# A change to a kernel

A Trainium2 kernel in raw Bass. Each change is traced through the code before it is run; then its result is given, and at the end why.

## The inputs

From the reference program:

~~~python
kernel_name = 'mk_metaformer_d2_conv_nchw512_r4_cc1b7e'
~~~

The reference program's inputs, by name, type and shape:

~~~text
x: float32 [2, 128, 64, 64]
L0_conv_w1: float32 [128, 1, 64, 1]
L0_conv_w2: float32 [128, 1, 1, 64]
L0_conv_g1: float32 [128]
L0_conv_b1: float32 [128]
L0_conv_g2: float32 [128]
L0_conv_b2: float32 [128]
L0_conv_lw1: float32 [256, 128]
L0_conv_lb1: float32 [256]
L0_conv_lw2: float32 [128, 256]
L0_conv_lb2: float32 [128]
L0_ffn_Wr: float32 [8, 128]
L0_ffn_br: float32 [8]
L0_ffn_W1: float32 [8, 128, 512]
L0_ffn_b1: float32 [8, 512]
L0_ffn_W2: float32 [8, 512, 128]
L0_ffn_b2: float32 [8, 128]
L1_conv_w1: float32 [8, 128]
L1_conv_b1: float32 [8]
L1_conv_w2: float32 [128, 8]
L1_conv_b2: float32 [128]
L1_ffn_gate_w: float32 [128, 8]
L1_ffn_gate_b: float32 [8]
L1_ffn_w1: float32 [8, 128, 512]
L1_ffn_b1: float32 [8, 512]
L1_ffn_w2: float32 [8, 512, 128]
L1_ffn_b2: float32 [8, 128]
~~~

## The kernel

This version passes the check below. Parts that the changes do not touch are left out, as marked.

~~~python
from contextlib import ExitStack
import numpy as np
import concourse.bass as bass
from concourse import mybir
ALU = mybir.AluOpType
ACT = mybir.ActivationFunctionType
AX = mybir.AxisListType
F32 = mybir.dt.float32
BF16 = mybir.dt.bfloat16
I32 = mybir.dt.int32
U32 = mybir.dt.uint32
P = 128
IMAGES, SIDE = 2, 64
TOKENS = SIDE * SIDE
BLOCKS = TOKENS // P
GROUP = 4
GROUPS = BLOCKS // GROUP
EXPERTS, CHOICES, HIDDEN = 8, 2, 512
CHUNKS = HIDDEN // P
PAIRS = CHOICES * TOKENS
SLOTS = 256
HALVES = SLOTS // P
FULL = -((EXPERTS * P - PAIRS) // SLOTS)
SPLIT = -((2 * FULL - (PAIRS - EXPERTS) // P - EXPERTS) // HALVES)
TILES = FULL + SPLIT
LOADS = FULL + SPLIT * HALVES
EMPTY = 2 * PAIRS
RING = 4
W_RING = 6
QUARTERS = 4
KERNELS = 7
BANDS = 3
SHARED = SIDE * 3 // 4
UNITS = 4
# ... lines 35 to 43 stand in the diff
AFTER_UP, AFTER_DOWN = 0.3, 0.6
def mixing(b, read, state, norm, route, slots, rows, invert):
    u = 2 + b
    steps = [(read, "outputs", b, 0, 1, 2, 3)]
    steps += [(state[q], "mix_state", b, q) for q in range(QUARTERS)]
    steps += [(norm, "mix_norm", b, *range(QUARTERS)), (norm, "mix_score", b), (norm + AFTER_UP, "mix_score_out", b)]
    for half in range(2):
# ... lines 51 to 59 left out
    mixing(0, read=3, state=(6, 7, 7.6, 8), norm=11, route=(28.6, 29.3), slots=32, rows=(31, 32.6, 33, 34),
           invert=(35.6, 36.6, 37, 38)),
    mixing(1, read=0, state=(2, 2.6, 3, 4), norm=5, route=(23.6, 24.3), slots=26.6, rows=(26, 27, 27.6, 28),
           invert=(29, 30, 30.6, 31)),
# ... lines 64 to 66 left out
class Count:
    def __init__(self, sem, eng):
        self.sem, self.eng, self.n = sem, eng, 0
    def step(self, ins=None):
        self.n += 1
        if ins is not None:
            ins.then_inc(self.sem, 1)
    def wait(self, back=0):
# ... lines 75 to 79 left out
        self.first, self.last = run[0] * TILES, (run[-1] + 1) * TILES - 1
    def at(self, d=0):
# ... lines 82 to 95 left out
        unit, at = self.at(d)
# ... lines 97 to 106 left out
        if round(at, 1) in between:
# ... lines 108 to 110 left out
        step(Tile(unit, j), lambda part, j=j: insert(j + part))
# ... lines 112 to 117 left out
def plan(u, **work):
    found = {}
    for at, name, *args in WHEN[u]:
        if name in work:
            at = round(at, 1)
# ... lines 123 to 129 stand in the diff
        def ps(name, shape, dt=F32):
            return ctx.enter_context(nc.psum_tensor(name, shape, dt))
        def sem(name):
            return ctx.enter_context(nc.semaphore(name))
        xn_rows = [nc.dram_tensor(f"xn_rows{u}", [TOKENS, P], F32).ap() for u in range(UNITS)]
        y_rows = [nc.dram_tensor(f"y_rows{u}", [PAIRS, P], F32).ap() for u in range(UNITS)]
        state = [sb(f"state{b}", [P, TOKENS]) for b in range(IMAGES)]
        tok = [sb(f"tok{b}", [P, BLOCKS, P]) for b in range(IMAGES)]
        work = [sb(f"work{i}", [P, TOKENS]) for i in range(3)]
        tok_flat = [t[:].rearrange("p t c -> p (t c)") for t in tok]
        work_tok = [w[:].rearrange("p (t c) -> p t c", t=BLOCKS) for w in work]
        ident = sb("ident", [P, P])
        ones = sb("ones", [P, P], BF16)
        before = sb("before", [P, P], BF16)
# ... lines 144 to 146 left out
        unit_step = sb("unit_step", [P, 2 * EXPERTS])
# ... lines 148 to 153 left out
        par_e = sb("par_e", [EXPERTS, ROWS])
        router_b = par[:, 0:2 * EXPERTS].rearrange("p (l e) -> p l e", l=2)
        mix_w1T = par[:, 2 * EXPERTS:3 * EXPERTS]
# ... lines 157 to 163 stand in the diff
        mean = sb("mean", [P, BLOCKS])
# ... lines 165 to 178 stand in the diff
        za = sb("za", [P, BLOCKS, EXPERTS])
        zb = sb("zb", [P, BLOCKS, EXPERTS])
        prob = sb("prob", [P, BLOCKS, EXPERTS])
# ... lines 182 to 188 left out
        seats = sb("seats", [P, 3, 2 * EXPERTS])
        seat_thr = sb("seat_thr", [P, 2, EXPERTS])
        n_tiles_i = sb("n_tiles_i", [P, EXPERTS], I32)
# ... lines 192 to 204 stand in the diff
        tile_expert = [sb(f"tile_expert{i}", [P, LOADS], I32) for i in range(2)]
        tile_rows = [sb(f"tile_rows{i}", [P, TILES, 2, HALVES], U32) for i in range(2)]
        gap_parts = sb("gap_parts", [P, GROUPS])
# ... lines 208 to 217 left out
        def one_hots(u, k):
# ... lines 219 to 222 left out
            return (lanes[:, 0:P * BLOCKS // 2].bitcast(BF16).rearrange("p (g q t) -> p g q t", g=GROUPS, t=GROUP),
                    blocks[:, 0:TILES * HALVES * BLOCKS].bitcast(BF16)
                    .rearrange("p (g a q t) -> p g a q t", a=2, g=GROUPS, t=GROUP))
        xT_ps = ps("xT_ps", [P, 512])
        h_ps = [ps(f"h_ps{i}", [P, 2, SLOTS]) for i in range(2)]
        yT_ps = ps("yT_ps", [P, 512])
        yr_ps = ps("yr_ps", [P, 4, P])
# ... lines 230 to 236 stand in the diff
        s_freed = [sem(f"turn_bank{i}_freed") for i in range(2)]
        s_acc = sem("acc_bank_filled")
        s_acc_free = sem("acc_bank_freed")
        s_ready = sem("vector_result_for_tensor")
        s_ln_odd = sem("odd_group_normalised_by_scalar")
        s_ln = sem("normalised_group_for_tensor")
        s_state = sem("state_for_tensor")
# ... lines 244 to 251 stand in the diff
        s_rows = sem("tile_rows_ready")
        s_hot = sem("one_hots_ready")
        s_hot_used = sem("one_hots_used")
# ... lines 255 to 265 left out
        s_buf = sem("work_buffers_free")
        s_y_in = [[sem(f"outputs{u}_piece{q}_loaded") for q in range(GROUPS if u == UNITS - 1 else QUARTERS)]
# ... lines 268 to 276 stand in the diff
            return GROUPS if u == UNITS - 1 else QUARTERS
        def piece(u, q):
            return slice(q * BLOCKS // pieces(u), (q + 1) * BLOCKS // pieces(u))
        def combined(u):
            return IMAGES * GROUPS // 2 + 2 * IMAGES * GROUPS + (u - IMAGES) * GROUPS
        def groups_of(*quarters):
            return [g for q in quarters for g in range(q * GROUPS // QUARTERS, (q + 1) * GROUPS // QUARTERS)]
        def banks_read(eng, n):
            for i in range(2):
                eng.wait_ge(s_freed[i], (n + 1 - i) // 2 + 1)
        block = ctx.enter_context(nc.Block())
        @block.sync
        def _(sp):
            loads = [0]
            def load_weights(upto):
                while loads[0] < upto:
                    n = loads[0]
                    unit, i = divmod(n, LOADS)
                    layer, b = divmod(unit, IMAGES)
                    if i == 0:
                        sp.wait_ge(s_experts, unit + 1)
                    if n >= W_RING:
                        sp.wait_ge(s_y_sb, tile_of_load(n - W_RING) + 1)
# ... lines 300 to 304 left out
            def store_normalised(u):
                for q in range(QUARTERS):
                    sp.wait_ge(s_xn, u * QUARTERS + q + 1)
                    sp.dma_start(xn_rows[u].rearrange("(p t) c -> p t c", t=BLOCKS)[:, quarter(q), :],
                                 work_tok[0][:, quarter(q), :]).then_inc(s_xn_st[u], 16)
            def load_outputs(u, *quarters):
                if quarters[0] == 0:
                    last = Tile(u, TILES - 1)
                    for d in range(RING):
                        sp.wait_ge(s_scat[last.slot(RING, -d)], last.landed(-d, HALVES))
                    sp.wait_ge(s_buf, u + 1)
# ... lines 316 to 320 left out
            def store_image(b):
                u = UNITS - IMAGES + b
                for q in range(pieces(u)):
                    sp.wait_ge(s_ln, combined(u) + (q + 1) * GROUPS // pieces(u))
                    sp.dma_start(out[b][:, piece(u, q), :], tok[b][:, piece(u, q), :]).then_inc(s_done, 16)
            def weights(u):
                end = LOADS * (next(r[-1] for r in RUNS if u in r) + 1)
                def step(t, mid):
# ... lines 329 to 342 stand in the diff
            sp.wait_ge(s_done, 16 * sum(pieces(u) for u in range(UNITS - IMAGES, UNITS)))
        @block.gpsimd
        def _(pool):
            big = dict(allow_small_or_imprecise_dtypes=True)
            pool.memset(ident[:], 0.0).then_inc(s_const, 1)
            pool.wait_ge(s_const, 1)
# ... lines 349 to 361 stand in the diff
            pool.iota(seat_no[:, 0:FULL], [[HALVES, FULL]], base=0, channel_multiplier=0, **big).then_inc(s_const, 1)
            pool.iota(seat_no[:, FULL:LOADS], [[1, LOADS - FULL]], base=HALVES * FULL, channel_multiplier=0, **big) \
                .then_inc(s_const, 1)
            pool.memset(unit_step[:], 1.0).then_inc(s_const, 1)
            pool.iota(row_hi[:], [[TOKENS, CHOICES]], base=0, channel_multiplier=BLOCKS, **big).then_inc(s_const, 1)
# ... lines 367 to 381 stand in the diff
                if t.old(d - RING):
                    pool.wait_ge(s_xt_ps, t.done(d - RING))
                for h in range(HALVES):
                    pool.indirect_dma_start(xg[:, s, h, :], None, xn_rows[unit],
                                            bass.IndirectOffsetOnAxis(ap=tile_rows[unit % 2][:, at, 0, h:h + 1], axis=0)) \
# ... lines 387 to 396 left out
            for u in range(UNITS):
                if begins_run(u):
                    pool.wait_ge(s_rows, u + 1)
                    pool.wait_ge(s_xn_st[u], 16 * QUARTERS)
                    for d in range(G_AHEAD):
                        gather(Tile(u, 0), d)
                def step(t, mid):
                    if t.has(G_AHEAD):
                        if t.at(G_AHEAD) == (u + 1, 0):
                            pool.wait_ge(s_rows, u + 2)
                            pool.wait_ge(s_xn_st[u + 1], 16 * QUARTERS)
                        gather(t, G_AHEAD)
                    if t.has(-2):
                        scatter(t, -2)
                tile_steps(u, step, plan(u))
        @block.scalar
        def _(act):
            turned = Count(s_turned, act)
            def next_bank():
                s = turned.n % 2
                turned.step()
                turned.wait()
                return s, turn_ps[:, s, :]
            def to_tokens(b, *parts):
                for g in [g for part in parts for g in range(part * GROUPS // 2, (part + 1) * GROUPS // 2)]:
                    s, bank = next_bank()
                    act.activation(tok[b][:, g * GROUP:(g + 1) * GROUP, :], bank.rearrange("p (t c) -> p t c", t=GROUP),
                                   ACT.Copy).then_inc(s_freed[s], 1)
            def copy_group(dst, g, sums=None):
                s, bank = next_bank()
                more = {} if sums is None else dict(accum_out=sums[:, g:g + 1])
                act.activation(dst[:, g * 512:(g + 1) * 512], bank, ACT.Copy, **more).then_inc(s_freed[s], 1)
# ... lines 429 to 436 left out
            def activate(t):
# ... lines 438 to 442 left out
                for c in range(CHUNKS):
                    if c % 2 == 0:
                        act.wait_ge(s_h_ps, t.done(0, 2, c // 2 + 1))
                    for h, cols in columns(t):
                        ins = act.activation(hT[:, s, c, cols], h_ps[c // 2][:, c % 2, cols], func,
                                             bias=expert[:, t.load(h) % W_RING, BIAS + c:BIAS + c + 1])
                    if c % 2:
                        ins.then_inc(s_h_sb, 1)
            def copy_y(t, d):
# ... lines 452 to 455 left out
                for h, cols in columns(t, d):
                    ins = act.activation(yT[:, s, cols], yT_ps[:, cols], ACT.Identity,
                                         bias=expert[:, t.load(h, d) % W_RING, EXPERT - 1:EXPERT])
                ins.then_inc(s_y_sb, 1)
# ... lines 460 to 465 left out
            def route_exp(u):
                act.wait_ge(s_exp_in, 2 + u)
                act.activation(prob[:], za[:], ACT.Exp).then_inc(s_exp, 1)
                turned.n += 2
            def route_turn(u, *parts):
                to_tokens(u % IMAGES, *parts)
            def route_rows(u, *parts):
# ... lines 473 to 479 stand in the diff
                                             bias=shift[:, t:t + 1], scale=rstd[:, t:t + 1])
                    ins.then_inc(s_xn, 1)
            def mix_state(b, *parts):
                to_channels(state[b], *parts)
            def mix_norm(b, *parts):
                to_channels(work[1], *parts, sums=gap_parts)
            def mix_score(b):
                turned.n += 2
            def last_products():
                u = UNITS - 1
                for q in range(pieces(u)):
                    act.wait_ge(s_y_in[u][q], 16 * CHOICES)
                    for t in range(BLOCKS)[piece(u, q)]:
                        ins = act.activation(work_tok[CHOICES][:, t, :], work_tok[CHOICES][:, t, :], ACT.Copy,
                                             scale=share[u % IMAGES][:, CHOICES - 1, t:t + 1])
                    ins.then_inc(s_shared, 1)
            def tiles(u):
                if begins_run(u):
                    copy_x(Tile(u, 0), 0)
                def step(t, mid):
                    if t.has(1):
                        copy_x(t, 1)
                    if t.has(0):
                        activate(t)
                    mid(AFTER_UP)
                    if t.has(-1):
                        copy_y(t, -1)
                    mid(AFTER_DOWN)
                    if t.has(-2):
# ... lines 509 to 532 stand in the diff
            for u in range(UNITS):
                tiles(u)
            last_products()
            assert turned.n == BANKS
        @block.tensor
        def _(pe):
            used = [0]
            def use():
                n = used[0]
                used[0] += 1
                pe.wait_ge(s_freed[n % 2], n // 2 + 1)
                return turn_ps[:, n % 2, :]
            def turn_blocks(source, group, to_tokens=True):
                bank = use()
                for k in range(GROUP):
                    t = group * GROUP + k
                    mm = pe.transpose(bank[:, k * P:(k + 1) * P], source(t), ident[:])
                mm.then_inc(s_turned, 1)
            def channel(b):
                return lambda t: state[b][:, t * P:(t + 1) * P]
# ... lines 553 to 557 left out
            def route_products(u, *parts):
                layer, b = divmod(u, IMAGES)
                if parts[0] == 0:
                    pe.wait_ge(s_acc_free, 2 * u + 1)
                for t in [t for part in parts for t in range(part * BLOCKS // 2, (part + 1) * BLOCKS // 2)]:
                    mm = pe.matmul(acc_ps[:, t * EXPERTS:(t + 1) * EXPERTS], channel(b)(t), routerT[:, layer, :],
                                   start=True, stop=True)
                if parts[-1] == 1:
                    mm.then_inc(s_acc, 1)
            def route_slots(u):
                wait_ready()
                for lhs in (before, ones):
                    bank = use()
                    pe.matmul(bank[:, 0:EXPERTS * BLOCKS], lhs[:], chosen_any[:].rearrange("p e t -> p (e t)"),
                              start=True, stop=True).then_inc(s_turned, 1)
            def route_invert(u, k, half):
                pe.wait_ge(s_acc_free, 2 * u + 2)
                n = TILES * HALVES
                pe.wait_ge(s_hot, (u * CHOICES + k) * 2 + half + 1)
                hot_lane, hot_block = one_hots(u, k)
                for t in range(half * HALF, (half + 1) * HALF):
                    mm = pe.matmul(acc_ps[:, 0:2 * n], hot_lane[:, t // GROUP, :, t % GROUP],
# ... lines 580 to 582 left out
                mm.then_inc(s_hot_used, 1)
            ready = [0]
            def wait_ready():
                ready[0] += 1
                pe.wait_ge(s_ready, ready[0])
            def turn_x(t, d):
# ... lines 589 to 593 left out
                mm.then_inc(s_xt_ps, 1)
            def up(t):
# ... lines 596 to 598 left out
                for c in range(CHUNKS):
# ... lines 600 to 604 left out
                    if c % 2:
                        mm.then_inc(s_h_ps, 1)
            def down(t, d):
# ... lines 608 to 610 left out
                for h, cols in columns(t, d):
                    for c in range(CHUNKS):
                        if c % 2 == 0 and h == 0:
                            pe.wait_ge(s_h_sb, t.done(d, 2, c // 2 + 1))
                        mm = pe.matmul(yT_ps[:, cols], expert[:, t.load(h, d) % W_RING, HIDDEN + c * P:HIDDEN + (c + 1) * P],
                                       hT[:, s, c, cols], start=(c == 0), stop=(c == CHUNKS - 1))
                mm.then_inc(s_y_ps, 1)
            def turn_y(t, d):
# ... lines 619 to 622 left out
                for h in range(HALVES):
                    mm = pe.transpose(yr_ps[:, h, :], yT[:, s, h * P:(h + 1) * P], ident[:])
                mm.then_inc(s_yr_ps, 1)
# ... lines 626 to 629 left out
            def mix_score(b):
                wait_ready()
                bank = use()
                pe.matmul(bank[0:EXPERTS, 0:1], mix_w1T, gap[:], start=True, stop=True).then_inc(s_turned, 1)
            def mix_score_out(b):
                wait_ready()
                bank = use()
                pe.matmul(bank[:, 0:1], mix_w2T, mix_h[:], start=True, stop=True).then_inc(s_turned, 1)
            def tiles(u):
                if begins_run(u):
                    turn_x(Tile(u, 0), 0)
                def step(t, mid):
                    if t.has(1):
                        turn_x(t, 1)
                    if t.has(0):
                        up(t)
                    mid(AFTER_UP)
                    if t.has(-1):
                        down(t, -1)
                    mid(AFTER_DOWN)
                    if t.has(-2):
                        turn_y(t, -2)
# ... lines 652 to 656 left out
            def turn_back(source, groups=range(GROUPS)):
                for g in groups:
                    ln[0] += 1
# ... lines 660 to 670 stand in the diff
                        pe.wait_ge(s_ln_odd, (b * GROUPS + g + 1) // 2)
                    else:
                        ln[0] += 1
                        pe.wait_ge(s_ln, ln[0])
# ... lines 675 to 711 stand in the diff
            for k in range(CHOICES):
                for half in range(2):
                    route_invert(0, k, half)
            for u in range(UNITS):
                tiles(u)
        @block.vector
        def _(dve):
            own = Count(s_own, dve)
            groups = Count(s_ln, dve)
            turned = Count(s_turned, dve)
            def op(ins):
                own.step(ins)
                own.wait()
            def read():
                bank = turned.n % 2
                turned.step()
                turned.wait()
                return turn_ps[:, bank, :]
            def rsqrt(v, y, tmp):
                op(dve.tensor_scalar(tmp.bitcast(I32), v.bitcast(I32), 1, None, ALU.logical_shift_right))
                op(dve.tensor_scalar(y.bitcast(I32), tmp.bitcast(I32), -1.0, float(0x5F3759DF), ALU.mult, ALU.add))
                for _ in range(3):
                    op(dve.tensor_tensor(tmp, y, y, ALU.mult))
                    op(dve.scalar_tensor_tensor(tmp, tmp, -0.5, v, ALU.mult, ALU.mult))
                    op(dve.scalar_tensor_tensor(y, tmp, 1.5, y, ALU.add, ALU.mult))
            def moments(st, n, m, v, tmp, eps):
                op(dve.tensor_tensor(tmp, st[:, :, 1], st[:, :, 4], ALU.subtract))
                op(dve.tensor_tensor(m, st[:, :, 1], st[:, :, 4], ALU.add))
                op(dve.tensor_scalar(m, m, 0.5, None, ALU.mult))
                op(dve.scalar_tensor_tensor(tmp, tmp, 0.25, tmp, ALU.mult, ALU.mult))
                op(dve.tensor_tensor(v, st[:, :, 2], st[:, :, 5], ALU.add))
                op(dve.scalar_tensor_tensor(v, v, 1.0 / (2 * n), tmp, ALU.mult, ALU.add))
                op(dve.tensor_scalar(v, v, eps, None, ALU.add))
            def token_stats(eps, to=rstd):
                moments(stats[:], P // 2, mean[:], var[:], tmp_s[:], eps)
                rsqrt(var[:], to[:], tmp_s[:])
            def set_shift(to=shift, scale=rstd):
                op(dve.scalar_tensor_tensor(to[:], mean[:], -1.0, scale[:], ALU.mult, ALU.mult))
                dve.sem_inc(s_stats, 1)
            def to_tokens(b):
                for g in range(GROUPS):
                    s = turned.n % 2
                    turned.step()
                    dve.wait_ge(s_freed[s], (turned.n - 1) // 2 + 2)
                    for t in range(g * GROUP, (g + 1) * GROUP):
                        ins = dve.bn_stats(stats[:, t, :], tok[b][:, t, :])
                op(ins)
# ... lines 759 to 761 left out
            def normalise(src, dst):
                for g in range(GROUPS):
                    for t in range(g * GROUP, (g + 1) * GROUP):
                        ins = dve.tensor_scalar(dst[:, t, :], src[:, t, :], mean[:, t:t + 1], rstd[:, t:t + 1],
                                                ALU.subtract, ALU.mult)
                    groups.step(ins)
            def bc(ap, shape):
                return ap.to_broadcast(shape)
# ... lines 770 to 784 stand in the diff
                op(dve.tensor_scalar(router_sum[:], router_sum[:], -1.0 / P, None, ALU.mult))
                dve.tensor_scalar(router[:, 0, :], router[:, 0, :], router_sum[:, 0:1], None, ALU.add)
# ... lines 787 to 810 stand in the diff
            rsqrt(var[:, 0:2], rstd[:, 0:2], tmp_s[:, 0:2])
            op(dve.tensor_tensor(line_mul[:], gamma, rstd[:, 0:2], ALU.mult))
            op(dve.tensor_tensor(line_add[:], mean[:, 0:2], line_mul[:], ALU.mult))
            op(dve.tensor_tensor(line_add[:], beta, line_add[:], ALU.subtract))
            for k in range(2):
                line = lines[:, k, :, :].rearrange("p b s -> p (b s)")
# ... lines 817 to 854 stand in the diff
                op(dve.tensor_tensor(chosen[:, k, :, :].rearrange("p e t -> p t e"), zb[:],
                                     bc(top[:, 1, :].unsqueeze(2), [P, BLOCKS, EXPERTS]), ALU.is_equal))
            def route(u):
                layer, b = divmod(u, IMAGES)
# ... lines 859 to 862 left out
                if u:
                    dve.wait_ge(s_xn, u * QUARTERS)
# ... lines 865 to 869 left out
                dve.sem_inc(s_acc_free, 1)
# ... lines 871 to 873 left out
                dve.sem_inc(s_exp_in, 1)
                op(dve.scalar_tensor_tensor(zb[:], za[:], 0.0, ranks, ALU.is_ge, ALU.mult))
                one_hot(0)
                first = chosen[:, 0, :, :].rearrange("p e t -> p t e")
# ... lines 878 to 882 left out
                dve.tensor_tensor(chosen_any[:], chosen[:, 0, :, :], chosen[:, 1, :, :], ALU.add).then_inc(s_ready, 1)
                bank = read()
                op(dve.tensor_copy(prefix[:].rearrange("p e t -> p (e t)"), bank[:, 0:EXPERTS * BLOCKS]))
                dve.sem_inc(s_freed[(turned.n - 1) % 2], 1)
                bank = read()
                op(dve.tensor_copy(total[:].rearrange("p e t -> p (e t)"), bank[:, 0:EXPERTS * BLOCKS]))
                dve.sem_inc(s_freed[(turned.n - 1) % 2], 1)
# ... lines 890 to 912 left out
                def tile_experts():
# ... lines 914 to 923 left out
                    dve.sem_inc(s_experts, 1)
# ... lines 925 to 950 left out
                if layer:
                    dve.sem_inc(s_buf, 1)
# ... lines 953 to 975 left out
                if u == 1:
                    dve.wait_ge(s_xn_st[0], 16 * QUARTERS)
                    for q in range(QUARTERS):
# ... lines 979 to 981 left out
                        ins.then_inc(s_xn, 1)
            def combine(u):
# ... lines 984 to 999 left out
                groups.wait()
            def mix(b):
# ... lines 1002 to 1004 left out
                dve.wait_ge(s_xn_st[1 + b], 16 * QUARTERS)
# ... lines 1006 to 1010 left out
                dve.tensor_scalar(gap[:], gap[:], 1.0 / TOKENS, None, ALU.mult).then_inc(s_ready, 1)
# ... lines 1012 to 1021 left out
                def grow_down(low=0, high=SIDE, n=BANDS):
                    for r in bands(max(low, 1), min(high, last), n):
                        ins = dve.tensor_tensor(pool_in[:, r, :], across[:, r.start - 1:r.stop - 1, :],
                                                across[:, r.start + 1:r.stop + 1, :], ALU.max)
                    rows = slice(0 if low == 0 else last, SIDE if high == SIDE else 1, last)
                    inner = slice(1 if low == 0 else edge, last if high == SIDE else 2, edge - 1)
                    op(dve.tensor_copy(pool_in[:, rows, :], across[:, inner, :]))
                def with_centre(to):
                    for r in bands(0, SIDE):
                        ins = dve.tensor_tensor(to[:, r, :], across[:, r, :], pool_in[:, r, :], ALU.max)
                    op(ins)
                def add_weighted(k, low=0, high=SIDE, n=BANDS):
                    for r in bands(low, high, n):
                        part = slice(r.start * SIDE, r.stop * SIDE)
                        ins = dve.scalar_tensor_tensor(state[b][:, part], work[1][:, part], mix_hot[:, 0, k:k + 1],
# ... lines 1037 to 1040 left out
                dve.sem_inc(s_freed[(turned.n - 1) % 2], 1)
                dve.sem_inc(s_ready, 1)
# ... lines 1043 to 1045 left out
                dve.sem_inc(s_freed[(turned.n - 1) % 2], 1)
# ... lines 1047 to 1065 left out
                half = SIDE // 2
                for low, high in ((0, half), (half, SIDE)):
                    grow_across(low + (low > 0), high + (high < SIDE), 2)
# ... lines 1069 to 1075 stand in the diff
                combine(b)
                mix(b)
                route(2 + b)
            for b in range(IMAGES):
                combine(2 + b)
                if b == 0:
                    dve.sem_inc(s_buf, 1)
LAYERS = [("L0_ffn_W1", "L0_ffn_b1", "L0_ffn_W2", "L0_ffn_b2"), ("L1_ffn_w1", "L1_ffn_b1", "L1_ffn_w2", "L1_ffn_b2")]
def laid_out(inputs):
    a = {name: np.asarray(value, dtype=np.float32) for name, value in inputs.items()}
    chunked = (EXPERTS, CHUNKS, P)
    experts = np.stack([np.concatenate(
        [a[w1],
# ... lines 1089 to 1103 stand in the diff
    nc = bacc.Bacc("TRN2", target_bir_lowering=False, num_devices=1)
    arrays, args = {}, {}
    for name, a in laid_out(inputs).items():
        a = np.ascontiguousarray(a)
# ... lines 1108 to 1110 left out
    build(nc, out=out, **args)
# ... lines 1112 to 1114 left out
~~~

## The check

Each version is built for the chip and then run in the instruction-level simulator with its race detector on. The run must end, and the outputs must be finite and agree with the reference within bounds. A version can fail by a data race, a semaphore race, a deadlock, NaN or inf, wrong values, a read of memory that it has not written, or a refusal by the build. The simulator fills memory that was never written with NaN and refuses most reads of bytes that still belong to an earlier tile.

## Change 1, to the kernel above

~~~diff
--- before.py
+++ after.py
@@ -35,9 +35,9 @@
 HALF = BLOCKS // 2
 BIAS = 2 * HIDDEN
 EXPERT = BIAS + CHUNKS + 1
-FIRST = 5 * P + 7
+FIRST = 7 * P + 6
 LATER = 3 * EXPERTS + 1
-ROWS = 3 * P + 1
+ROWS = 4 * P + 1
 W_AHEAD = 4
 G_AHEAD = 4
 RUNS = [(0, 1), (2, 3)]
@@ -123,7 +123,7 @@
             before = found.get(at)
             found[at] = (lambda before=before, f=work[name], args=args: (before and before(), f(*args)))
     return found
-def build(nc, x, experts, first, later, rows, out):
+def build(nc, x, x_tokens, experts, first, later, rows, out):
     with ExitStack() as ctx:
         def sb(name, shape, dt=F32):
             return ctx.enter_context(nc.sbuf_tensor(name, shape, dt))
@@ -157,7 +157,8 @@
         mix_b2 = par[:, 3 * EXPERTS:LATER]
         router = par_e[:, 0:2 * P].rearrange("e (l c) -> e l c", l=2)
         mix_w2T = par_e[:, 2 * P:3 * P]
-        mix_b1 = par_e[:, 3 * P:ROWS]
+        mix_b1 = par_e[:, 3 * P:3 * P + 1]
+        gate_b2 = par_e[0:1, 3 * P + 1:ROWS]
         router_sum = sb("router_sum", [EXPERTS, 2])
         routerT = sb("routerT", [P, 2, EXPERTS])
         stats = sb("stats", [P, BLOCKS, 6])
@@ -165,14 +166,14 @@
         rstd = sb("rstd", [P, BLOCKS])
         var = sb("var", [P, BLOCKS])
         shift = sb("shift", [P, BLOCKS])
-        first_shift = [shift, sb("shift1", [P, BLOCKS])]
-        first_rstd = [rstd, sb("rstd1", [P, BLOCKS])]
         tmp_s = sb("tmp_s", [P, BLOCKS])
         line_mul = sb("line_mul", [P, 2])
         line_add = sb("line_add", [P, 2])
         dots = sb("dots", [P, IMAGES])
-        gates = sb("gates", [P, 5, IMAGES])
-        soft = sb("soft", [IMAGES, 3, P])
+        gate = sb("gate", [P, IMAGES])
+        half_no = sb("half_no", [P, IMAGES])
+        dots_in = sb("dots_in", [P, IMAGES, IMAGES])
+        soft = sb("soft", [IMAGES, 2, P])
         soft_s = sb("soft_s", [IMAGES, 4])
         hid = sb("hid", [P, 2, IMAGES])
         z = sb("z", [P, BLOCKS, EXPERTS])
@@ -192,13 +193,15 @@
         place = sb("place", [P, CHOICES, BLOCKS])
         place_i = sb("place_i", [P, 3, CHOICES, BLOCKS], I32)
         shared = sb("shared", [P, P * BLOCKS // 2])
-        lw1T, lw2T = [shared[:, i * 2 * P:(i + 1) * 2 * P].rearrange("p (a j) -> p a j", a=2) for i in range(2)]
-        conv_w = shared[:, 4 * P:5 * P].rearrange("p (k s) -> p k s", k=2)
-        gamma, beta, lb1 = [shared[:, 5 * P + 2 * i:5 * P + 2 * i + 2] for i in range(3)]
-        lb2 = shared[:, 5 * P + 6:5 * P + 7]
-        spread = shared[:, 8 * P:12 * P].rearrange("p (a b j) -> p a b j", a=IMAGES, b=IMAGES)
+        lw1 = shared[:, 0:4 * P].rearrange("p (k j) -> p k j", k=IMAGES)
+        lw2T = shared[:, 4 * P:6 * P].rearrange("p (a c) -> p a c", a=2)
+        conv_w = shared[:, 6 * P:7 * P].rearrange("p (k s) -> p k s", k=2)
+        gamma, beta, lb1 = [shared[:, 7 * P + 2 * i:7 * P + 2 * i + 2] for i in range(3)]
         lines = shared[:, 12 * P:14 * P].rearrange("p (k b s) -> p k b s", k=2, b=IMAGES)
         hot_blocks = sb("hot_blocks", [P, TILES * HALVES * BLOCKS])
+        first_stats = hot_blocks[:, 0:12 * BLOCKS].rearrange("p (t s) -> p t s", s=6)
+        first_mean, first_var, first_tmp, first_rstd, first_shift = [
+            hot_blocks[:, (12 + 2 * i) * BLOCKS:(14 + 2 * i) * BLOCKS] for i in range(5)]
         place_b = sb("place_b", [P, 2, CHOICES, BLOCKS], BF16)
         tile_e = sb("tile_e", [P, 2, LOADS])
         rows_f = sb("rows_f", [P, 2, TILES * HALVES])
@@ -230,7 +233,9 @@
         turn_ps = ps("turn_ps", [P, 2, 512])
         acc_ps = ps("acc_ps", [P, 512])
         s_par = sem("params_loaded")
-        s_x = [[sem(f"image{b}_part{q}_loaded") for q in range(2)] for b in range(IMAGES)]
+        s_first = sem("gate_parameters_loaded")
+        s_x = [sem(f"image{b}_loaded") for b in range(IMAGES)]
+        s_x_tok = [[sem(f"image{b}_tokens{q}_loaded") for q in range(QUARTERS)] for b in range(IMAGES)]
         s_const = sem("constants_made")
         s_own = sem("vector_steps")
         s_turned = sem("turn_bank_filled")
@@ -244,8 +249,8 @@
         s_exp_in = sem("exp_input_ready")
         s_exp = sem("exp_done")
         s_stats = sem("token_statistics_ready")
-        s_mul = sem("product_with_conv_weights_made")
-        s_mul_used = sem("product_in_work2_summed")
+        s_mul = sem("product_with_column_weights_made")
+        s_sum = sem("product_with_column_weights_summed")
         s_xn = sem("normalised_rows_ready")
         s_xn_st = [sem(f"normalised_rows_stored{u}") for u in range(UNITS)]
         s_experts = sem("tile_experts_ready")
@@ -268,9 +273,9 @@
                   for u in range(UNITS)]
         s_shared = sem("last_outputs_times_shares")
         s_done = sem("output_stored")
-        PARAMETERS = 3
-        IDENT, CONSTS = 2, 17
-        BANKS = (4 * GROUPS + 1 + 5) + UNITS * (GROUPS + 2) + IMAGES * (2 * GROUPS + 2)
+        PARAMETERS = 2
+        IDENT, CONSTS = 2, 18
+        BANKS = (1 + 2 * GROUPS + 3) + UNITS * (GROUPS + 2) + IMAGES * (2 * GROUPS + 2)
         def quarter(q):
             return slice(q * BLOCKS // QUARTERS, (q + 1) * BLOCKS // QUARTERS)
         def pieces(u):
@@ -329,14 +334,14 @@
                     if t.has():
                         load_weights(min(end, t.load(t.parts() - 1) + 1 + W_AHEAD))
                 tile_steps(u, step, plan(u, route_store=store_normalised, outputs=load_outputs, last_store=store_image))
-            for b in range(IMAGES):
-                for q in range(2):
-                    h = TOKENS // 2
-                    sp.dma_start(state[b][:, q * h:(q + 1) * h],
-                                 x[b].rearrange("c h w -> c (h w)")[:, q * h:(q + 1) * h]).then_inc(s_x[b][q], 16)
-            sp.dma_start(shared[:, 0:FIRST], first).then_inc(s_par, 16)
             sp.dma_start(par[:], later).then_inc(s_par, 16)
             sp.dma_start(par_e[:], rows).then_inc(s_par, 16)
+            for b in range(IMAGES):
+                for q in range(QUARTERS):
+                    sp.dma_start(tok[b][:, quarter(q), :], x_tokens[b][:, quarter(q), :]).then_inc(s_x_tok[b][q], 16)
+            sp.dma_start(shared[:, 0:FIRST], first).then_inc(s_first, 16)
+            for b in range(IMAGES):
+                sp.dma_start(state[b][:], x[b].rearrange("c h w -> c (h w)")).then_inc(s_x[b], 16)
             store_normalised(0)
             for u in range(UNITS):
                 weights(u)
@@ -349,13 +354,15 @@
             pool.affine_select(out=ident[:], in_=ident[:], compare_op=ALU.not_equal, fill=1.0, base=0,
                                pattern=[[-1, P]], channel_multiplier=1).then_inc(s_const, 1)
             pool.memset(ones[:], 1.0).then_inc(s_const, 1)
-            pool.memset(spread, 0.0).then_inc(s_const, 1)
+            pool.memset(half_no[:], 1.0).then_inc(s_const, 1)
             pool.memset(resets[:], 1.0).then_inc(s_const, 1)
             pool.wait_ge(s_const, IDENT + 3)
             pool.affine_select(out=before[:], in_=ones[:], compare_op=ALU.is_ge, fill=0.0, base=-1,
                                pattern=[[1, P]], channel_multiplier=-1).then_inc(s_const, 1)
-            pool.affine_select(out=spread, in_=spread, compare_op=ALU.not_equal, fill=1.0, base=0,
-                               pattern=[[P, IMAGES], [-1, IMAGES], [1, P]], channel_multiplier=-2).then_inc(s_const, 1)
+            for b in range(IMAGES):
+                pool.affine_select(out=half_no[:, b:b + 1], in_=half_no[:, b:b + 1], compare_op=ALU.is_ge, fill=0.0,
+                                   base=(P // 2 - 1, -P // 2)[b], pattern=[[0, 1]], channel_multiplier=2 * b - 1) \
+                    .then_inc(s_const, 1)
             pool.memset(resets[:, :, 0:1], 0.0).then_inc(s_const, 1)
             pool.iota(lane[:], [[1, P], [0, GROUP]], base=0, channel_multiplier=0, **big).then_inc(s_const, 1)
             pool.iota(block_no[:], [[1, TILES * HALVES], [0, GROUP]], base=0, channel_multiplier=0, **big).then_inc(s_const, 1)
@@ -367,15 +374,6 @@
             pool.iota(row_lo[:], [[1, BLOCKS]], base=1, channel_multiplier=0, **big).then_inc(s_const, 1)
             pool.iota(rank_no[:], [[-1, EXPERTS]], base=EXPERTS, channel_multiplier=0, **big).then_inc(s_const, 1)
             pool.iota(step_no[:], [[1, KERNELS]], base=0, channel_multiplier=0, **big).then_inc(s_const, 1)
-            pool.wait_ge(s_par, 16 * PARAMETERS)
-            for b in range(IMAGES):
-                banks_read(pool, (3 + b) * GROUPS)
-                img, by_h = (m.rearrange("p (h w) -> p h w", h=SIDE) for m in (work[b][:], tok_flat[b]))
-                pool.tensor_tensor(by_h, img, conv_w[:, 0, :].unsqueeze(2).to_broadcast([P, SIDE, SIDE]), ALU.mult) \
-                    .then_inc(s_mul, 1)
-            pool.wait_ge(s_mul_used, 1)
-            pool.tensor_tensor(work[2][:].rearrange("p (h w) -> p h w", h=SIDE)[:, 0:SHARED, :], img[:, 0:SHARED, :],
-                               conv_w[:, 1, :].unsqueeze(1).to_broadcast([P, SHARED, SIDE]), ALU.mult).then_inc(s_mul, 1)
             def gather(t, d):
                 s = t.slot(RING, d)
                 unit, at = t.at(d)
@@ -473,7 +471,7 @@
                 if parts[0] == 0:
                     if u:
                         act.wait_ge(s_xn_st[u - 1], 16 * QUARTERS)
-                    act.wait_ge(s_stats, IMAGES + u + 1)
+                    act.wait_ge(s_stats, u + 2)
                 for part in parts:
                     for t in range(BLOCKS)[quarter(part)]:
                         ins = act.activation(work_tok[0][:, t, :], tok[u % IMAGES][:, t, :], ACT.Identity,
@@ -509,24 +507,24 @@
                         copy_rows(t, -2)
                 tile_steps(u, step, plan(u, route_turn=route_turn, route_exp=route_exp, mix_state=mix_state, mix_norm=mix_norm,
                                               route_rows=route_rows, mix_score=mix_score))
+            turned.n += 1
+            act.wait_ge(s_stats, 1)
             for b in range(IMAGES):
-                to_tokens(b, 0, 1)
-            for b in range(IMAGES):
-                act.wait_ge(s_stats, b + 1)
                 for g in range(GROUPS + 1):
                     if g < GROUPS:
                         if g % 2:
                             for t in range(g * GROUP, (g + 1) * GROUP):
+                                i = b * BLOCKS + t
                                 ins = act.activation(tok[b][:, t, :], tok[b][:, t, :], ACT.Identity,
-                                                     bias=first_shift[b][:, t:t + 1], scale=first_rstd[b][:, t:t + 1])
+                                                     bias=first_shift[:, i:i + 1], scale=first_rstd[:, i:i + 1])
                             ins.then_inc(s_ln_odd, 1)
                     if g:
                         copy_group(work[b], g - 1)
+            turned.n += 2
+            act.wait_ge(s_exp_in, 1)
+            act.activation(soft[:, 0, :], turn_ps[0:IMAGES, (turned.n - 1) % 2, 0:P], ACT.Exp, bias=soft_s[:, 1:2],
+                           accum_out=soft_s[:, 2:3]).then_inc(s_exp, 1)
             turned.n += 1
-            act.wait_ge(s_exp_in, 1)
-            act.activation(soft[:, 1, :], soft[:, 0, :], ACT.Exp, bias=soft_s[:, 1:2], accum_out=soft_s[:, 2:3]) \
-                .then_inc(s_exp, 1)
-            turned.n += 5
             route_turn(0, 0, 1)
             route_exp(0)
             route_rows(0, *range(QUARTERS))
@@ -660,11 +658,12 @@
                     pe.wait_ge(s_ln, ln[0])
                     turn_blocks(source, g)
             pe.wait_ge(s_const, IDENT)
-            for b in range(IMAGES):
-                for g in range(GROUPS):
-                    if g % (GROUPS // 2) == 0:
-                        pe.wait_ge(s_x[b][g // (GROUPS // 2)], 16)
-                    turn_blocks(channel(b), g)
+            wait_ready()
+            bank = use()
+            for layer in range(2):
+                mm = pe.transpose(bank[:, layer * EXPERTS:(layer + 1) * EXPERTS], router[:, layer, :],
+                                  ident[0:EXPERTS, 0:EXPERTS])
+            mm.then_inc(s_turned, 1)
             def turn_first(b):
                 for g in range(GROUPS):
                     if g % 2:
@@ -675,37 +674,31 @@
                     turn_blocks(lambda t: tok[b][:, t, :], g)
             turn_first(0)
             turn_first(1)
-            pe.wait_ge(s_par, 16 * PARAMETERS)
+            chunk = TOKENS // GROUPS
+            for b in range(IMAGES):
+                pe.wait_ge(s_mul, b + 1)
+                for g in range(GROUPS):
+                    mm = pe.matmul(h_ps[b][:].rearrange("p a s -> p (a s)"), ident[:],
+                                   tok_flat[b][:, g * chunk:(g + 1) * chunk], start=(g == 0), stop=(g == GROUPS - 1))
+                mm.then_inc(s_sum, 1)
+            pe.wait_ge(s_const, CONSTS)
+            pe.wait_ge(s_first, 16)
             wait_ready()
             bank = use()
-            for layer in range(2):
-                mm = pe.transpose(bank[:, layer * EXPERTS:(layer + 1) * EXPERTS], router[:, layer, :],
-                                  ident[0:EXPERTS, 0:EXPERTS])
-            mm.then_inc(s_turned, 1)
-            pe.wait_ge(s_const, CONSTS)
-            wait_ready()
-            bank = use()
-            for row in range(IMAGES):
-                for b in range(IMAGES):
-                    mm = pe.matmul(bank[:, row:row + 1], spread[:, row, b, :], dots[:, b:b + 1],
-                                   start=(b == 0), stop=(b == IMAGES - 1))
+            for j in range(2):
+                for k in range(IMAGES):
+                    mm = pe.matmul(bank[:, j * IMAGES:(j + 1) * IMAGES], lw1[:, k, j * P:(j + 1) * P], dots_in[:, k, :],
+                                   start=(k == 0), stop=(k == IMAGES - 1))
             mm.then_inc(s_turned, 1)
             wait_ready()
             bank = use()
+            pe.matmul(bank[0:IMAGES, 0:P], unit_step[0:1, 0:IMAGES], gate_b2, start=True, stop=False)
             for j in range(2):
-                mm = pe.matmul(bank[:, j * IMAGES:(j + 1) * IMAGES], lw1T[:, j, :], gates[:, 0, :], start=True, stop=True)
+                mm = pe.matmul(bank[0:IMAGES, 0:P], hid[:, j, :], lw2T[:, j, :], start=False, stop=(j == 1))
             mm.then_inc(s_turned, 1)
             wait_ready()
             bank = use()
-            for j in range(2):
-                mm = pe.matmul(bank[:, 0:IMAGES], lw2T[:, j, :], hid[:, j, :], start=(j == 0), stop=(j == 1))
-            mm.then_inc(s_turned, 1)
-            wait_ready()
-            bank = use()
-            pe.transpose(bank[0:IMAGES, 0:P], gates[:, 1, :], ident[:]).then_inc(s_turned, 1)
-            wait_ready()
-            bank = use()
-            pe.transpose(bank[:, 0:IMAGES], soft[:, 2, :], ident[0:IMAGES, 0:IMAGES]).then_inc(s_turned, 1)
+            pe.transpose(bank[:, 0:IMAGES], soft[:, 1, :], ident[0:IMAGES, 0:IMAGES]).then_inc(s_turned, 1)
             route_turn(0, 0, 1)
             route_products(0, 0, 1)
             route_slots(0)
@@ -770,15 +763,6 @@
             for i in range(2):
                 dve.sem_inc(s_freed[i], 1)
             dve.sem_inc(s_acc_free, 1)
-            for b in range(IMAGES):
-                to_tokens(b)
-                token_stats(1e-6, first_rstd[b])
-                set_shift(first_shift[b], first_rstd[b])
-                for g in range(0, GROUPS, 2):
-                    for t in range(g * GROUP, (g + 1) * GROUP):
-                        ins = dve.tensor_scalar(tok[b][:, t, :], tok[b][:, t, :], mean[:, t:t + 1],
-                                                first_rstd[b][:, t:t + 1], ALU.subtract, ALU.mult)
-                    groups.step(ins)
             def parameters():
                 dve.wait_ge(s_par, 16 * PARAMETERS)
                 op(dve.tensor_reduce(router_sum[:], router, AX.X, ALU.add))
@@ -787,24 +771,36 @@
                 dve.tensor_scalar(router[:, 1, :], router[:, 1, :], router_sum[:, 1:2], None, ALU.add).then_inc(s_ready, 1)
                 bank = read()
                 dve.tensor_copy(routerT[:].rearrange("p l e -> p (l e)"), bank[:, 0:2 * EXPERTS]).then_inc(s_freed[(turned.n - 1) % 2], 1)
-            dve.wait_ge(s_par, 16 * PARAMETERS)
+            parameters()
+            for b in range(IMAGES):
+                for q in range(QUARTERS):
+                    dve.wait_ge(s_x_tok[b][q], 16)
+                    for t in range(BLOCKS)[quarter(q)]:
+                        ins = dve.bn_stats(first_stats[:, b * BLOCKS + t, :], tok[b][:, t, :])
+            op(ins)
+            moments(first_stats, P // 2, first_mean, first_var, first_tmp, 1e-6)
+            rsqrt(first_var, first_rstd, first_tmp)
+            op(dve.scalar_tensor_tensor(first_shift, first_mean, -1.0, first_rstd, ALU.mult, ALU.mult))
+            dve.sem_inc(s_stats, 1)
+            for b in range(IMAGES):
+                for g in range(0, GROUPS, 2):
+                    for t in range(g * GROUP, (g + 1) * GROUP):
+                        i = b * BLOCKS + t
+                        ins = dve.tensor_scalar(tok[b][:, t, :], tok[b][:, t, :], first_mean[:, i:i + 1],
+                                                first_rstd[:, i:i + 1], ALU.subtract, ALU.mult)
+                    groups.step(ins)
+            dve.wait_ge(s_first, 16)
             for b in range(IMAGES):
                 turned.n += GROUPS
                 banks_read(dve, turned.n)
                 img, by_h, by_w = (m.rearrange("p (h w) -> p h w", h=SIDE) for m in (work[b][:], tok_flat[b], work[2][:]))
-                if b == 0:
-                    op(dve.tensor_tensor(by_w, img, bc(conv_w[:, 1, :].unsqueeze(1), [P, SIDE, SIDE]), ALU.mult))
-                    op(dve.tensor_reduce(lines[:, 1, b, :], by_w, AX.X, ALU.add))
-                    dve.sem_inc(s_mul_used, 1)
-                if b == 1:
-                    parameters()
-                dve.wait_ge(s_mul, b + 1)
-                op(dve.tensor_reduce(lines[:, 0, b, :], by_h.rearrange("p h w -> p w h"), AX.X, ALU.add))
-                if b == 1:
-                    op(dve.tensor_tensor(by_w[:, SHARED:, :], img[:, SHARED:, :],
-                                         bc(conv_w[:, 1, :].unsqueeze(1), [P, SIDE - SHARED, SIDE]), ALU.mult))
-                    dve.wait_ge(s_mul, b + 2)
-                    op(dve.tensor_reduce(lines[:, 1, b, :], by_w, AX.X, ALU.add))
+                dve.tensor_tensor(by_h, img, bc(conv_w[:, 0, :].unsqueeze(2), [P, SIDE, SIDE]), ALU.mult).then_inc(s_mul, 1)
+                op(dve.tensor_tensor(by_w, img, bc(conv_w[:, 1, :].unsqueeze(1), [P, SIDE, SIDE]), ALU.mult))
+                op(dve.tensor_reduce(lines[:, 1, b, :], by_w, AX.X, ALU.add))
+            for b in range(IMAGES):
+                dve.wait_ge(s_sum, b + 1)
+                op(dve.tensor_reduce(lines[:, 0, b, :], h_ps[b][:].rearrange("p a (h w) -> p w (a h)", w=SIDE),
+                                     AX.X, ALU.add))
             for k in range(2):
                 op(dve.bn_stats(stats[:, k, :], lines[:, k, :, :].rearrange("p b s -> p (b s)")))
             moments(stats[:, 0:2, :], SIDE, mean[:, 0:2], var[:, 0:2], tmp_s[:, 0:2], 1e-5)
@@ -817,38 +813,34 @@
                 op(dve.tensor_scalar(line, line, line_mul[:, k:k + 1], line_add[:, k:k + 1], ALU.mult, ALU.add))
                 op(dve.tensor_scalar(line, line, 0.0, None, ALU.max))
             op(dve.tensor_tensor(lines[:, 0, :, :], lines[:, 0, :, :], lines[:, 1, :, :], ALU.mult))
-            dve.tensor_reduce(dots[:], lines[:, 0, :, :], AX.X, ALU.add).then_inc(s_ready, 1)
-            bank = read()
-            op(dve.tensor_copy(gates[:, 0, :], bank[:, 0:IMAGES]))
-            dve.sem_inc(s_freed[(turned.n - 1) % 2], 1)
-            dve.sem_inc(s_ready, 1)
+            op(dve.tensor_reduce(dots[:], lines[:, 0, :, :], AX.X, ALU.add))
+            dve.wait_ge(s_const, CONSTS)
+            by_half = [P, IMAGES, IMAGES]
+            dve.tensor_tensor(dots_in[:], bc(dots[:].unsqueeze(2), by_half), bc(half_no[:].unsqueeze(1), by_half), ALU.mult) \
+                .then_inc(s_ready, 1)
             bank = read()
             op(dve.tensor_tensor(hid[:], bank[:, 0:2 * IMAGES].rearrange("p (a b) -> p a b", a=2),
                                  bc(lb1.unsqueeze(2), [P, 2, IMAGES]), ALU.add))
             dve.sem_inc(s_ready, 1)
             dve.sem_inc(s_freed[(turned.n - 1) % 2], 1)
             bank = read()
-            op(dve.tensor_scalar(gates[:, 1, :], bank[:, 0:IMAGES], lb2, None, ALU.add))
-            dve.sem_inc(s_ready, 1)
-            dve.sem_inc(s_freed[(turned.n - 1) % 2], 1)
-            bank = read()
-            op(dve.tensor_copy(soft[:, 0, :], bank[0:IMAGES, 0:P]))
-            op(dve.tensor_reduce(soft_s[:, 0:1], soft[:, 0, :], AX.X, ALU.max))
+            op(dve.tensor_reduce(soft_s[:, 0:1], bank[0:IMAGES, 0:P], AX.X, ALU.max))
             dve.tensor_scalar(soft_s[:, 1:2], soft_s[:, 0:1], -1.0, None, ALU.mult).then_inc(s_exp_in, 1)
             dve.wait_ge(s_exp, 1)
+            dve.sem_inc(s_freed[(turned.n - 1) % 2], 1)
             op(dve.reciprocal(soft_s[:, 3:4], soft_s[:, 2:3]))
-            op(dve.tensor_scalar(soft[:, 2, :], soft[:, 1, :], soft_s[:, 3:4], None, ALU.mult))
+            op(dve.tensor_scalar(soft[:, 1, :], soft[:, 0, :], soft_s[:, 3:4], None, ALU.mult))
             dve.sem_inc(s_ready, 1)
-            dve.sem_inc(s_freed[(turned.n - 1) % 2], 1)
             bank = read()
-            op(dve.tensor_copy(gates[:, 2, :], bank[:, 0:IMAGES]))
+            op(dve.tensor_copy(gate[:], bank[:, 0:IMAGES]))
             dve.sem_inc(s_freed[(turned.n - 1) % 2], 1)
             def halves():
                 for q in range(2):
                     yield slice(q * TOKENS // 2, (q + 1) * TOKENS // 2)
-            def gate(b):
+            def add_gated(b):
+                dve.wait_ge(s_x[b], 16)
                 for half in halves():
-                    dve.scalar_tensor_tensor(state[b][:, half], work[b][:, half], gates[:, 2, b:b + 1],
+                    dve.scalar_tensor_tensor(state[b][:, half], work[b][:, half], gate[:, b:b + 1],
                                              state[b][:, half], ALU.mult, ALU.add).then_inc(s_state, 1)
             def one_hot(k):
                 op(dve.tensor_reduce(top[:, 1, :], zb[:], AX.X, ALU.max))
@@ -1069,7 +1061,7 @@
                     grow_down(low, high, 2)
                     add_weighted(KERNELS - 1, low, high, 2).then_inc(s_state, 1)
             for b in range(IMAGES):
-                gate(b)
+                add_gated(b)
                 route(b)
             dve.sem_inc(s_buf, 1)
             for b in range(IMAGES):
@@ -1089,15 +1081,17 @@
          a[w2].reshape(*chunked, P).transpose(0, 2, 1, 3).reshape(EXPERTS, P, HIDDEN),
          a[b1].reshape(chunked).transpose(0, 2, 1),
          a[b2][:, :, None]], axis=2) for w1, b1, w2, b2 in LAYERS])
-    lw1T = a["L0_conv_lw1"].T
+    lw1 = a["L0_conv_lw1"].T.reshape(P // 2, IMAGES, 2 * P)
     lw2T = a["L0_conv_lw2"].T.reshape(2, P, P).transpose(1, 0, 2).reshape(P, 2 * P)
-    first = np.concatenate([lw1T, lw2T, a["L0_conv_w1"].reshape(P, SIDE), a["L0_conv_w2"].reshape(P, SIDE),
-                            a["L0_conv_g1"][:, None], a["L0_conv_g2"][:, None], a["L0_conv_b1"][:, None],
-                            a["L0_conv_b2"][:, None], a["L0_conv_lb1"].reshape(2, P).T, a["L0_conv_lb2"][:, None]], axis=1)
+    first = np.concatenate([np.concatenate([lw1, lw1]).reshape(P, 4 * P), lw2T, a["L0_conv_w1"].reshape(P, SIDE),
+                            a["L0_conv_w2"].reshape(P, SIDE), a["L0_conv_g1"][:, None], a["L0_conv_g2"][:, None],
+                            a["L0_conv_b1"][:, None], a["L0_conv_b2"][:, None], a["L0_conv_lb1"].reshape(2, P).T], axis=1)
     later = np.concatenate([np.tile(a["L0_ffn_br"][None], (P, 1)), np.tile(a["L1_ffn_gate_b"][None], (P, 1)),
                             a["L1_conv_w1"].T, a["L1_conv_b2"][:, None]], axis=1)
-    rows = np.concatenate([a["L0_ffn_Wr"], a["L1_ffn_gate_w"].T, a["L1_conv_w2"].T, a["L1_conv_b1"][:, None]], axis=1)
-    return dict(x=a["x"], experts=experts, first=first, later=later, rows=rows)
+    rows = np.concatenate([a["L0_ffn_Wr"], a["L1_ffn_gate_w"].T, a["L1_conv_w2"].T, a["L1_conv_b1"][:, None],
+                           np.tile(a["L0_conv_lb2"][None], (EXPERTS, 1))], axis=1)
+    x_tokens = a["x"].reshape(IMAGES, P, BLOCKS, P).transpose(0, 3, 2, 1)
+    return dict(x=a["x"], x_tokens=x_tokens, experts=experts, first=first, later=later, rows=rows)
 def kernel(**inputs):
     import concourse.bacc as bacc
     from concourse.bass_utils import run_bass_kernel_spmd
~~~

### Trace

1. Hunks in order.
 - Constants: FIRST = 902, ROWS = 513; `build` gains `x_tokens`.
 - par_e gains `gate_b2`.
 - `first_shift`/`first_rstd` leave their own tensors, and `gates` goes; `gate`, `half_no`, `dots_in` and a two-row `soft` arrive.
 - `shared` is re-sliced, `spread` goes, and first-layer statistics live in `hot_blocks`.
 - Semaphores: s_first, s_x per image, s_x_tok per quarter, s_sum; PARAMETERS 2, CONSTS 18, a new BANKS.
 - sync: new loads. Pool: half_no is made, products removed.
 - ACT: token turns removed, Exp reads PSUM. PE: router first, h_ps sums, new gate products.
 - DVE: statistics, products and gate rewritten. Host: new layouts.

2. Sizes. TOKENS 4096, BLOCKS 32, GROUPS 8. FULL = 28, SPLIT = 8, TILES = 36. hot_blocks has 36*2*32 = 2304 columns. first_stats takes 0:384, seen as [P,64,6]; five arrays of 64 end at (14+8)*32 = 704. They fit without overlap. `shared` has 2048 columns: lw1 0:512, lw2T 512:768, conv_w 768:896, six columns to 902, lines 1536:1792, all disjoint. The host `first` is 512+256+64+64+4+2 = 902. The host `rows` is 128*3+1+128 = 513, so gate_b2 is 385:513, 128 wide. SBUF: rstd1, shift1, gates and 512 bytes of soft go; 512 bytes of par_e and 32 small bytes come, so use does not grow.

3. Constants. Increments: ident 2, ones, half_no, resets (5), before 6, half_no selects 7 and 8, resets 9, lane 10, block_no 11, seat_no 12 and 13, unit_step 14, row_hi 15, row_lo 16, rank_no 17, step_no 18. CONSTS 18 matches. The wait for IDENT + 3 = 5 covers the half_no memset before its selects. Column 0 has 63 - p >= 0, so ones for p < 64; column 1 has p - 64 >= 0.

4. Loads. `x.reshape(2,128,32,128).transpose(0,3,2,1)` gives [b, p, t, c] with token t*128+p, which is what the removed transposes of `state[b][:, t*P:(t+1)*P]` produced. Each quarter has its own semaphore, waited at 16 before bn_stats. s_par now gets two DMAs, 32 = 16*2. The removed PE wait on s_par covered par_e; PE now reaches router and gate_b2 through wait_ready, whose increment follows DVE's s_par wait. lw1 and lw2T have `pe.wait_ge(s_first, 16)`, and conv_w, gamma and lb1 have DVE's s_first wait. state is first touched in add_gated, after `dve.wait_ge(s_x[b], 16)`.

5. First statistics. Is any of them read too soon? `op(ins)` follows the 64th bn_stats, and the moments and rsqrt steps are each op'd. `sem_inc(s_stats, 1)` follows the op on first_shift, so ACT's wait for 1 sees rstd and shift, and tok too through DVE's DMA waits. Only one increment precedes the routes, so route u brings s_stats to u+2, the new route_rows value. s_ln still gets 4+4 = 8 increments, the IMAGES*GROUPS//2 in `combined`; s_ln_odd still runs 1 to 8.

6. Turn banks. PE uses: router 0, turns 1..16, hidden 17, logits 18, soft 19; 20 in all, as BANKS says. ACT: 1, then 16 copies to 17, += 2 to 19, += 1 to 20. DVE: read to 1, += 8 twice to 17, three reads to 20. Image 0: banks_read(9) waits bank 0 for 6 (uses 0,2,4,6,8 plus the initial one) and bank 1 for 5. Image 1: banks_read(17) waits 10 and 9, again exactly the frees. Use 2 waits s_freed[0] >= 2, which needs DVE's router copy; ACT cannot increment that semaphore until use 2 is filled, so two incrementers are not interchangeable.

7. tok reuse. by_h overwrites tok[b]. Could a transpose still be reading it? Each ACT copy frees a bank only after the transpose group that filled it, and DVE waits for all eight, so no. The same chain covers ACT's in-place odd groups and its copies into work[b]. PE waits s_mul >= 1, then 2; both products are issued by DVE without needing s_sum, so no cycle forms. For image 0 PE first finishes turn_first(1), whose even groups DVE normalised before any product; there is no deadlock.

8. h_ps sums. Each h_ps[b] is 512 fp32, one 2 KiB bank, which is the Trainium skill's PSUM limit for one matmul output. chunk = 512 columns is eight rows of 64; start at g = 0, then accumulation with identity. The view "p w (a h)" has a stride 256 = 4*64, so (a h) is a run of 8 at step 64; the reduce gives the sum over h for each w. s_sum b+1 precedes the read, and the two images use different banks, so DVE on h_ps[0] does not meet PE on h_ps[1]. The later expert writes by PE to h_ps follow wait_ready after the op'd reduces. by_w in work[2] is reduced under op before image 1 reuses it.

9. Gate meaning. Old spread put dots[p,b] at 2p+b = j + 128*row. New dots_in[p,k,i] = dots[p,k]*half_no[p,i], and lw1[p,k] = lw1T row 2(p%64)+k. Output column i sums p in half i over k: the same product. The column order bank[:, 2j+i] matches hid's "(a b)". Each start covers its own columns, and the j = 0 group is complete before the j = 1 start, which per the skill's PSUM page clears bits, not data.

10. Logits. [1,2] ones by [1,128] gate_b2 opens the group, then hid[:, j, :] (128x2) by lw2T[:, j, :] (128x128) accumulates into [2,128]. unit_step is 1.0, and PE has waited CONSTS. Is the K=1 then K=128 pair a row-tile conflict? Both start at partition 0, so they are not separate row tiles. s_ready count: router, dots_in, hid, soft; four waits on PE.

11. Exp in PSUM. ACT index 18 % 2 = 0 is the logits bank. DVE has finished the max under op before s_exp_in, then waits s_exp before freeing bank 0, so ACT and DVE never share it. soft_s columns 1 and 2 are ordered by s_exp_in and s_exp. soft[:,1,:] is op'd before s_ready; its transpose lands in bank 1 and becomes gate.

12. hot_blocks reuse by one_hots comes in route, after DVE's own last use; ACT's reads of first_rstd ended before the copies DVE waited for. one_hots' writers are left out. work[0] is rewritten by route_rows(0) only after s_stats 2, later than add_gated(0). Pool's lost waits guarded only its removed products.

13. Every count and layout closes. The riskiest new access is the by_h write over tok[b], closed by `banks_read(dve, turned.n)`; second is ACT's Exp out of PSUM, closed by `dve.wait_ge(s_exp, 1)` before the free. The remaining doubt lies in left-out lines. The forecast is a pass.

Verdict before the run: it passes the check (chance of passing: 85 in 100).

### Result

The version passed the check. It also gave the right result on a Trainium2 chip.

## Why change 1 passed

A near version failed with a data race:

~~~text
RaceCondition: Serialization hazard (Pool instruction with Q7 core 4 writing SBUF partitions 64-79 then Pool instruction with Q7 core 0 writing SBUF partitions 64-79): the earlier instruction is Pool instruction #11 and engine Pool is only synchronized with Pool instructions through #10 when the current instruction issues; two Q7 cores both reading, or both writing, the same 16 SBUF partitions at the same time can corrupt data and hang the Pool engine (seen on trn2 hardware). Make the Pool engine wait for the earlier instruction's completion before it issues the current one.
Earlier instruction:
[cut]
~~~

From that version to this one:

~~~diff
--- before.py
+++ after.py
@@ -355,5 +355,5 @@
                                pattern=[[-1, P]], channel_multiplier=1).then_inc(s_const, 1)
             pool.memset(ones[:], 1.0).then_inc(s_const, 1)
-            pool.memset(half_no[:], 0.0).then_inc(s_const, 1)
+            pool.memset(half_no[:], 1.0).then_inc(s_const, 1)
             pool.memset(resets[:], 1.0).then_inc(s_const, 1)
             pool.wait_ge(s_const, IDENT + 3)
@@ -361,6 +361,7 @@
                                pattern=[[1, P]], channel_multiplier=-1).then_inc(s_const, 1)
             for b in range(IMAGES):
-                rows_b = slice(b * P // IMAGES, (b + 1) * P // IMAGES)
-                pool.memset(half_no[rows_b, b:b + 1], 1.0).then_inc(s_const, 1)
+                pool.affine_select(out=half_no[:, b:b + 1], in_=half_no[:, b:b + 1], compare_op=ALU.is_ge, fill=0.0,
+                                   base=(P // 2 - 1, -P // 2)[b], pattern=[[0, 1]], channel_multiplier=2 * b - 1) \
+                    .then_inc(s_const, 1)
             pool.memset(resets[:, :, 0:1], 0.0).then_inc(s_const, 1)
             pool.iota(lane[:], [[1, P], [0, GROUP]], base=0, channel_multiplier=0, **big).then_inc(s_const, 1)
~~~

The place nearest to breaking is how Pool makes `half_no`, the mask that is one on partitions 0-63 in column 0 and on 64-127 in column 1. The kernel issues `pool.affine_select(out=half_no[:, b:b+1], in_=half_no[:, b:b+1], ...)` over all 128 partitions. Its operands start at partition 0, so each Q7 core works on the same 16 partitions as in the other printed Pool constant instructions, which span the tile from partition 0. The memset they read is covered by `pool.wait_ge(s_const, IDENT + 3)`.

The near version used `pool.memset(half_no[rows_b, b:b + 1], 1.0)`. For b = 1 that operand starts at partition 64. Cores are counted from the operand's start, so core 0 writes 64-79, which core 4 writes in a full-span instruction. The message reports exactly that, core 4 then core 0, with Pool synchronized only through #10 and the earlier instruction being #11. The earlier one is likely the `before` select: it is issued after the wait for 5, and the b = 0 memset on 64 partitions gives core 4 no share.

The deciding rule comes from the message: two Q7 cores writing the same 16 partitions need a wait between the instructions. The GPSIMD page agrees that consecutive Pool instructions are no barrier between cores.

The trace in hindsight. The forecast was right. The recounts hold: 18 constants, 20 bank uses, `banks_read` thresholds 6 and 5, then 10 and 9.

Step 3 came closest. It showed that the selects give ones for p < 64 and p >= 64 and that the wait for 5 covers the memset, but it did not ask which Q7 core writes which partitions. Step 13 named other accesses as riskiest, so the hazard the near run exposes was left unexamined.

Step 5 rested on the part of `route` that is left out for its later statistics increments, and step 12 said that the writers of `one_hots` are left out. The pass in the simulator and the right result on the chip leave no sign of a fault in either place.

To carry over. When a Pool constant is built per partition half, check the start partition of each Pool operand: one starting at 64 beside full-span Pool instructions puts different Q7 cores on the same 16 partitions and needs a wait, while a full-span `affine_select` keeps each core on its own.
